# A change to a kernel

A Trainium2 kernel in Tile for eight cores. Each change is traced through the code before it is run; then its result is given, and at the end why.

## The inputs

From the reference program:

~~~python
kernel_name = 'mk_rec_standalone_d1_rec_eca47e'
def setup_float32(seed: int = 0):
    np.random.seed(seed)
    _w = jnp.asarray
    def _rec_inputs():
        import jax
        import jax.numpy as jnp
        _rk = jax.random.key(0)
        r_x = -0.000520686 + 1.00062 * jax.random.normal(jax.random.fold_in(_rk, 1), (4096, 32, 16), jnp.float32)
        return r_x
    r_x = _rec_inputs()
    def _L0_rec_setup():
        import jax, jax.numpy as jnp
        import numpy as np
        EPS = 1e-05
        ROWS, FIELDS, EMB = (4096, 32, 16)
        def _batchnorm(h, gamma, beta):
            mean = jnp.mean(h, axis=(0, 2), keepdims=True)
            var = jnp.var(h, axis=(0, 2), keepdims=True)
            return (h - mean) * jax.lax.rsqrt(var + EPS) * gamma[None, :, None] + beta[None, :, None]
        def _cin_layer(out, x, W, b, gamma, beta):
            r, _, e = x.shape
            h = jnp.einsum('rne,rfe->rnfe', out, x).reshape(r, -1, e)
            h = jnp.einsum('rce,oc->roe', h, W) + b[None, :, None]
            return _batchnorm(h, gamma, beta)
        key = jax.random.key(0)
        k = jax.random.split(key, 5)
        x = jax.random.normal(k[0], (ROWS, FIELDS, EMB), dtype=jnp.float32)
        W1 = jax.random.normal(k[1], (128, 1024), dtype=jnp.float32) * (1.0 / np.sqrt(1024))
        b1 = jax.random.normal(k[2], (128,), dtype=jnp.float32) * 0.01
        W2 = jax.random.normal(k[3], (128, 2048), dtype=jnp.float32) * (1.0 / np.sqrt(2048))
        b2 = jax.random.normal(k[4], (128,), dtype=jnp.float32) * 0.01
        g1 = jnp.ones((128,), jnp.float32)
        beta1 = jnp.zeros((128,), jnp.float32)
        g2 = jnp.ones((128,), jnp.float32)
        beta2 = jnp.zeros((128,), jnp.float32)
        return {'x': x, 'W1': W1, 'b1': b1, 'g1': g1, 'beta1': beta1, 'W2': W2, 'b2': b2, 'g2': g2, 'beta2': beta2}
    _L0_rec_all = _L0_rec_setup()
    _L0_rec_in = {k: v for k, v in _L0_rec_all.items() if k in ('W1', 'b1', 'g1', 'beta1', 'W2', 'b2', 'g2', 'beta2', )}
    del _L0_rec_all
    return {
        "r_x": r_x,
        "L0_rec_W1": _L0_rec_in["W1"],
        "L0_rec_b1": _L0_rec_in["b1"],
        "L0_rec_g1": _L0_rec_in["g1"],
        "L0_rec_beta1": _L0_rec_in["beta1"],
        "L0_rec_W2": _L0_rec_in["W2"],
        "L0_rec_b2": _L0_rec_in["b2"],
        "L0_rec_g2": _L0_rec_in["g2"],
        "L0_rec_beta2": _L0_rec_in["beta2"],
    }
def setup_inputs():
    return {k: jnp.asarray(v).astype(jnp.bfloat16) for k, v in setup_float32(0).items()}
~~~

## The kernel

This version passes the check below.

~~~python
from concourse import mybir
import concourse.bass as bass
MARKS = (0, 1, 2, 3, 8, 12, 16)
GROUPS = [(0, 1, 3), (0, 4, 3), (1, 4, 3), (2, 4, 3), (4, 5, 1), (3, 4, 3)]
POOL_GROUP = 5
ALL = [list(range(8))]
EPS = 1e-5
NTOK = 65536.0
def input_shard_spec():
    return {"r_x": (("core_a", "core_b", "hbm"), None, None)}
def kernel(tc, ins, outs):
    nc = tc.nc
    bf, f32 = mybir.dt.bfloat16, mybir.dt.float32
    A = mybir.ActivationFunctionType
    O = mybir.AluOpType
    X = mybir.AxisListType.X
    E = mybir.EngineType
    x, out = ins["r_x"], outs[0]
    diffs = set([0])
    for i, j, n in GROUPS:
        for k in range(n):
            d = (MARKS[j + k] - MARKS[i]) % 32
            diffs.add(min(d, 32 - d))
    assert diffs == set(range(17))
    with (
        tc.sbuf_pool(name="cst", bufs=1) as cp,
        tc.sbuf_pool(name="wrk", bufs=1) as wp,
        tc.tile_pool(name="dr", bufs=1, space=bass.MemoryType.DRAM) as dp,
        tc.psum_pool(name="ps", bufs=1) as pp,
        tc.manual_schedule(engines={E.PE, E.DVE, E.Activation, E.Pool, E.SP}),
    ):
        early = tc.sbuf_pool(name="early", bufs=1)
        ep = early.__enter__()
        cnt = [0]
        def psum(shape, dtype, bank):
            cnt[0] += 1
            return pp.tile(shape, dtype, name=f"ps{cnt[0]}", offset=2048 * bank)
        wz = cp.tile([128, 256], bf, name="wz")
        nc.vector.memset(wz[:], 0.0)
        def keep_warm(n, bank):
            pz = psum([128, 256], f32, bank)
            for _ in range(n):
                nc.tensor.matmul(pz[:], lhsT=wz[:, 0:128], rhs=wz[:], start=True, stop=True)
        xs = ep.tile([128, 4, 32, 16], bf, name="xs")
        xv = x.rearrange("(p a) f e -> p a (f e)", a=4)
        w1 = ep.tile([128, 1024], bf, name="w1")
        w2 = ep.tile([128, 2048], bf, name="w2")
        nc.sync.dma_start(out=xs[:, 0].rearrange("p f e -> p (f e)"), in_=xv[:, 0])
        nc.scalar.dma_start(out=w1[:], in_=ins["L0_rec_W1"][:, :])
        nc.scalar.dma_start(out=w2[:], in_=ins["L0_rec_W2"][:, :])
        nc.sync.dma_start(out=xs[:, 1:4].rearrange("p a f e -> p a (f e)"), in_=xv[:, 1:4])
        warm = cp.tile([128, 1], f32, name="warm")
        nc.vector.memset(warm[:], 1.0)
        nc.scalar.activation(out=warm[:], in_=warm[:], func=A.Sqrt)
        ident = cp.tile([128, 128], bf, name="ident")
        nc.gpsimd.memset(ident[:], 1.0)
        nc.gpsimd.affine_select(out=ident[:], in_=ident[:], compare_op=O.is_equal, fill=0.0, base=0,
                                pattern=[[-1, 128]], channel_multiplier=1)
        perm = ep.tile([128, 6, 4, 32], bf, name="perm")
        idq = ident[:].rearrange("p (q f) -> p q f", q=4)
        for n_, m in enumerate(MARKS[1:]):
            nc.vector.tensor_copy(out=perm[:, n_, :, 0 : 32 - m], in_=idq[:, :, m:32])
            nc.vector.tensor_copy(out=perm[:, n_, :, 32 - m : 32], in_=idq[:, :, 0:m])
        gb_raw = cp.tile([128, 4], bf, name="gb_raw")
        for k, nm in enumerate(("g1", "beta1", "g2", "beta2")):
            nc.sync.dma_start(out=gb_raw[:, k : k + 1], in_=ins["L0_rec_" + nm][:].unsqueeze(1))
        e16 = cp.tile([64, 128], f32, name="e16")
        nc.gpsimd.memset(e16[:], 0.0)
        for i in range(4):
            nc.gpsimd.affine_select(out=e16[:], in_=e16[:], compare_op=O.not_equal, fill=1.0, base=-16 * i,
                                    pattern=[[-1, 16], [0, 8]], channel_multiplier=1)
        mask4 = cp.tile([64, 4], f32, name="mask4")
        nc.gpsimd.memset(mask4[:], 1.0)
        nc.gpsimd.affine_select(out=mask4[:], in_=mask4[:], compare_op=O.is_ge, fill=0.0, base=0,
                                pattern=[[-16, 4]], channel_multiplier=1)
        nc.gpsimd.affine_select(out=mask4[:], in_=mask4[:], compare_op=O.is_ge, fill=0.0, base=15,
                                pattern=[[16, 4]], channel_multiplier=-1)
        m1 = cp.tile([8, 128], bf, name="m1")
        nc.gpsimd.memset(m1[:], 1.0)
        nc.gpsimd.affine_select(out=m1[:], in_=m1[:], compare_op=O.is_equal, fill=0.0, base=0,
                                pattern=[[0, 16], [1, 8]], channel_multiplier=-1)
        m2 = cp.tile([8, 4, 4, 4, 8], bf, name="m2")
        m2f = m2[:].rearrange("b j q g h -> b (j q g h)")
        nc.gpsimd.memset(m2[:], 0.0)
        for j in range(4):
            nc.gpsimd.memset(m2[:, j, :, j, :], -1.0 / NTOK)
        nc.gpsimd.affine_select(out=m2f, in_=m2f, compare_op=O.is_equal, fill=0.0, base=0,
                                pattern=[[0, 64], [1, 8]], channel_multiplier=-1)
        we = ep.tile([128, 48, 48], bf, name="we")
        w1v = w1[:].rearrange("o (u v) -> o u v", u=32)
        def wdiag(u0, v0):
            return bass.AP(we.tensor, 48 * u0 + v0, [list(we.ap[0]), [49, 32]])
        wslot, pairs = {}, [None] * 17
        n0 = 1
        for g, (i, j, n) in enumerate(GROUPS):
            for k in range(n):
                half = (MARKS[j + k] - MARKS[i]) % 32 == 16
                wslot[g, k] = 16 if half else n0
                pairs[wslot[g, k]] = (MARKS[i], MARKS[j + k])
                n0 += not half
        pairs[0] = (0, 0)
        rt = [ep.tile([128, 6, 512], bf, name=f"rt{a}") for a in range(4)]
        xt = cp.tile([128, 4, 512], bf, name="xt")
        w1t = cp.tile([128, 17, 128], bf, name="w1t")
        def xpose(dst, a):
            for k in range(4):
                for q in range(4):
                    nc.tensor.transpose(dst[32 * q : 32 * q + 32, 128 * k : 128 * k + 128], xs[:, a, :, 4 * k + q], ident[:])
        def rotmm(a, n, bank):
            t = psum([128, 512], f32, bank)
            nc.tensor.matmul(t[:], lhsT=perm[:, n].rearrange("p q f -> p (q f)"), rhs=xt[:, a], start=True, stop=True)
            return rt[a][:, n], t[:]
        psq0 = ep.tile([128, 1, 512], bf, name="psq0")
        keep_warm(10, 5)
        px = [psum([128, 1024], bf, b) for b in (7, 6)]
        xpose(px[0][:, 0:512], 0)
        nc.vector.tensor_copy(out=xt[:, 0], in_=px[0][:, 0:512])
        rots = [rotmm(0, n, n) for n in range(3)]
        xpose(px[1][:, 0:512], 1)
        rots.append(rotmm(0, 3, 3))
        nc.scalar.copy(out=rots[0][0], in_=rots[0][1])
        nc.scalar.copy(out=rots[1][0], in_=rots[1][1])
        rots.append(rotmm(0, 4, 0))
        nc.scalar.copy(out=rots[2][0], in_=rots[2][1])
        rots.append(rotmm(0, 5, 1))
        nc.vector.tensor_copy(out=we[:, 0:32, 0:32], in_=w1v)
        nc.vector.tensor_copy(out=we[:, 0:32, 32:48], in_=we[:, 0:32, 0:16])
        nc.vector.tensor_copy(out=we[:, 32:48], in_=we[:, 0:16])
        nc.vector.tensor_copy(out=xt[:, 1], in_=px[1][:, 0:512])
        xpose(px[1][:, 512:1024], 2)
        nc.vector.tensor_copy(out=xt[:, 2], in_=px[1][:, 512:1024])
        nc.scalar.copy(out=rots[3][0], in_=rots[3][1])
        xpose(px[0][:, 512:1024], 3)
        nc.scalar.copy(out=rots[4][0], in_=rots[4][1])
        xd1 = [None] + [dp.tile([4, 64, 512], bf, name=f"xd1_{a}") for a in range(1, 4)]
        xd2 = [dp.tile([32, 4, 512], bf, name=f"xd2_{a}") for a in range(4)]
        def spread(a):
            for h in range(2):
                nc.sync.dma_start(out=xd1[a][:, 32 * h : 32 * h + 32], in_=xt[:, a])
        def rotate(a):
            nc.sync.dma_start(out=rt[a][:, 0:3], in_=bass.AP(xd1[a].tensor, 512, [[64 * 512, 4], [512, 32], [1, 1536]]))
            for m in (4, 5, 6):
                nc.sync.dma_start(out=rt[a][:, m - 1], in_=xd1[a][:, MARKS[m] : MARKS[m] + 32])
        def xsrc(a, j):
            s = xd2[a][8 * j : 8 * j + 8]
            return s.rearrange("f q t -> f (q t)").unsqueeze(0).to_broadcast([16, 8, 2048])
        for b in range(4):
            pw = psum([128, 4, 128], f32, (4, 5, 6, 4)[b])
            for d in range(4 * b, 4 * b + 4):
                u, v = pairs[d]
                for n_, w_ in enumerate([(u, v), (v, u)] if d else [(0, 0)]):
                    for q in range(4):
                        nc.tensor.matmul(pw[32 * q : 32 * q + 32, d % 4], lhsT=wdiag(*w_), rhs=ident[:],
                                         start=n_ == 0, stop=n_ == (d > 0))
            nc.scalar.copy(out=w1t[:, 4 * b : 4 * b + 4], in_=pw[:])
            if b == 0:
                pw = psum([128, 128], bf, 2)
                for q in range(4):
                    nc.tensor.transpose(pw[32 * q : 32 * q + 32], wdiag(*pairs[16]), ident[:])
                nc.scalar.copy(out=w1t[:, 16], in_=pw[:])
                nc.scalar.activation(out=psq0[:, 0], in_=xt[:, 0], func=A.Square)
            if b == 3:
                nc.scalar.copy(out=xt[:, 3], in_=px[0][:, 512:1024])
        spread(1)
        spread(2)
        rotate(1)
        spread(3)
        rotate(2)
        rotate(3)
        stp = [[cp.tile([128, 10], f32, name=f"stp{l}{k}") for k in range(2)] for l in range(2)]
        for l in range(2):
            nc.gpsimd.memset(stp[l][0][:], 0.0)
            nc.gpsimd.memset(stp[l][1][:], 0.0)
            nc.gpsimd.memset(stp[l][1][:, 7:8], EPS / 8.0)
        gb = cp.tile([128, 4], f32, name="gb")
        nc.gpsimd.tensor_copy(out=gb[:], in_=gb_raw[:])
        bn = cp.tile([128, 2], f32, name="bn")
        for l in range(2):
            nc.gpsimd.tensor_scalar(out=bn[:, l : l + 1], in0=gb[:, 2 * l + 1 : 2 * l + 2], scalar1=NTOK, scalar2=None, op0=O.mult)
        b16 = cp.tile([128, 2], f32, name="b16")
        for l in range(2):
            nc.gpsimd.tensor_scalar(out=b16[:, l : l + 1], in0=gb[:, 2 * l + 1 : 2 * l + 2], scalar1=16.0, scalar2=None, op0=O.mult)
        bm = cp.tile([64, 4], f32, name="bm")
        nc.gpsimd.tensor_scalar(out=bm[:], in0=mask4[:], scalar1=bn[0:64, 0:1], scalar2=None, op0=O.mult)
        zs = {}
        def newz(l, a):
            zs[l, a] = wp.tile([128, 2048], bf, name="z", tag="z", bufs=5)
            return zs[l, a]
        def esum(z, dst, lo):
            t = wp.tile([128, 1024], bf, name="tree", tag="tree", bufs=1)
            nc.vector.tensor_tensor(out=t[lo:], in0=z[lo:, 0:1024], in1=z[lo:, 1024:2048], op=O.add)
            nc.vector.tensor_tensor(out=t[lo:, 0:512], in0=t[lo:, 0:512], in1=t[lo:, 512:1024], op=O.add)
            nc.vector.tensor_tensor(out=t[lo:, 0:256], in0=t[lo:, 0:256], in1=t[lo:, 256:512], op=O.add)
            nc.vector.tensor_tensor(out=dst, in0=t[lo:, 0:128], in1=t[lo:, 128:256], op=O.add)
        def src(a, m, n):
            return rt[a][:, m - 1 : m - 1 + n] if m else xt[:, a : a + 1]
        def sq(a):
            p = ep.tile([128, 1, 512], bf, name="psq", tag="psq", bufs=2)
            nc.scalar.activation(out=p[:, 0], in_=src(a, 0, 1)[:, 0], func=A.Square)
            return p
        def prod(a, g):
            i, j, n = GROUPS[g]
            eng = nc.gpsimd if g == POOL_GROUP else nc.vector
            p = ep.tile([128, 3, 512], bf, name="p1", tag="p1", bufs=7)
            in0 = src(a, i, 1)
            eng.tensor_tensor(out=p[:, 0:n], in0=in0.to_broadcast([128, n, 512]) if n > 1 else in0,
                              in1=src(a, j, n), op=O.mult)
            return p
        def l1mm(acc, p, d, k, first, last):
            for q in range(4):
                s = slice(32 * q, 32 * q + 32)
                nc.tensor.matmul(acc[q], lhsT=w1t[s, d, :], rhs=p[s, k, :],
                                 start=first, stop=last)
        hx, xx = {}, {}
        def load_x(a, j):
            xx[a, j] = wp.tile([128, 2048], bf, name="xx", tag="xx", bufs=8)
            nc.sync.dma_start(out=xx[a, j][:], in_=xsrc(a, j))
        def load_h(a, i):
            hx[a, i] = wp.tile([128, 2048], bf, name="hx", tag="hx", bufs=8)
            nc.sync.dma_start(out=hx[a, i][:],
                              in_=zs[0, a][16 * i : 16 * i + 16, :].unsqueeze(1).to_broadcast([16, 8, 2048]))
        def load_xh(a, part=slice(0, 8)):
            for f, n in (((load_x, 0), (load_h, 0), (load_x, 1), (load_x, 2), (load_x, 3),
                          (load_h, 1), (load_h, 2), (load_h, 3))[part]):
                f(a, n)
        sqs = {0: psq0}
        for a in range(4):
            bank = 4 * (a % 2)
            if a < 3:
                acc = psum([128, 2048], f32, bank)
                accq = [acc[:, 512 * q : 512 * q + 512] for q in range(4)]
            else:
                acc3 = [psum([128, 512], f32, bank + q) for q in range(4)]
                accq = [t[:] for t in acc3]
            ps = {0: prod(a, 0)}
            if a == 0:
                nc.vector.tensor_copy(out=rots[5][0], in_=rots[5][1])
            ps[POOL_GROUP] = prod(a, POOL_GROUP)
            for g in range(1, 5):
                ps[g] = prod(a, g)
            l1mm(accq, sqs[a], 0, 0, True, False)
            for g in range(6):
                for k in range(GROUPS[g][2]):
                    l1mm(accq, ps[g], wslot[g, k], k, False, g == 5 and k == 2)
            if a < 3:
                sqs[a + 1] = sq(a + 1)
                z = newz(0, a)
                nc.scalar.activation(out=z[:], in_=acc[:], func=A.Identity, accum_out=stp[0][0][:, a : a + 1])
                nc.scalar.activation(out=acc[:], in_=acc[:], func=A.Square, scale=1.0 / 256.0,
                                     accum_out=stp[0][1][:, a : a + 1])
        for a in range(4):
            nc.sync.dma_start(out=xd2[a][:].rearrange("f q t -> q f t"), in_=xt[:, a])
        load_xh(0, slice(0, 6))
        w2p = cp.tile([128, 4, 4, 128], bf, name="w2p")
        for i in range(4):
            nc.gpsimd.tensor_copy(out=w2p[:, i].rearrange("o j (n f) -> o j n f", n=16),
                                  in_=w2[:, 512 * i : 512 * i + 512].rearrange("o (n j f) -> o j n f", n=16, j=4))
        early.__exit__(None, None, None)
        late = tc.tile_pool(name="late", bufs=1, reuse_waits="tile")
        lp = late.__enter__()
        P2 = {}
        def prod2(a, c):
            P2[a, c] = lp.tile([128, 2048], bf, name="p2", tag="p2", bufs=16)
            eng = nc.gpsimd if c % 4 == 3 and (a, c) not in ((0, 3), (3, 11), (3, 15)) else nc.vector
            eng.tensor_tensor(out=P2[a, c][:], in0=hx[a, c // 4][:], in1=xx[a, c % 4][:], op=O.mult)
        prod2(0, 0)
        prod2(0, 1)
        def bank_sum(l, t, z, lo, col):
            n = t.shape[1]
            nc.vector.tensor_scalar(out=z[:, lo : lo + n], in0=t[:], scalar1=1.0, scalar2=0.0,
                                    op0=O.mult, op1=O.add, accum_out=stp[l][0][:, col : col + 1])
        def bank_sq(l, t, col):
            n = t.shape[1]
            junk = cp.tile([128, 512], bf, name="junk", tag="junk", bufs=2)
            nc.scalar.activation(out=junk[:, 0:n], in_=t[:], func=A.Square, scale=1.0 / 256.0,
                                 accum_out=stp[l][1][:, col : col + 1])
        z = newz(0, 3)
        pw2 = psum([128, 4, 4, 128], bf, 0)
        for i in range(4):
            for j in range(4):
                nc.tensor.transpose(pw2[:, i, j], w2p[:, i, j], ident[:])
        psel = psum([128, 512], f32, 2)
        nc.tensor.matmul(psel[:], lhsT=m1[:], rhs=m2f, start=True, stop=True)
        sel = cp.tile([128, 4, 128], bf, name="sel")
        for q in range(4):
            bank_sum(0, acc3[q], z, 512 * q, 3 + q)
            bank_sq(0, acc3[(q + 2) % 4], 3 + (q + 2) % 4)
        w2t = cp.tile([128, 4, 4, 128], bf, name="w2t")
        nc.scalar.copy(out=w2t[:].rearrange("p i j o -> p (i j o)"), in_=pw2[:].rearrange("p i j o -> p (i j o)"))
        pd = psum([128, 512], f32, 3)
        for a in range(4):
            for b in range(16):
                nc.tensor.matmul(pd[64:128, 128 * a : 128 * a + 128], lhsT=ident[:, 64:128],
                                 rhs=zs[0, a][:, 128 * b : 128 * b + 128], start=b == 0, stop=b == 15)
        def gather(dst, src_, l):
            with tc.collective(replica_groups=ALL, shared_outs=[dst[:]], sems=1) as cc:
                (recv,) = cc.sems
                n = cc.remote_dma_broadcast_einops(dst[:], src_[:], remote_sem=recv, repeat="R p f -> S p R f")
                cc.wait_inc(recv, n, acquire=[dst[:]])
        def stats_out(l):
            st = cp.tile([128, 2], f32, name=f"st{l}")
            for k in range(2):
                nc.vector.tensor_reduce(out=st[:, k : k + 1], in_=stp[l][k][:], op=O.add, axis=X)
            sta = cp.tile([128, 8, 2], f32, name=f"sta{l}")
            gather(sta, st, l)
            return sta
        def stats_in(l, sta):
            tot = cp.tile([128, 2], f32, name=f"tot{l}")
            nc.vector.tensor_reduce(out=tot[:], in_=sta[:].rearrange("p r k -> p k r"), op=O.add, axis=X)
            v = cp.tile([128, 2], f32, name=f"v{l}")
            nc.vector.scalar_tensor_tensor(out=v[:, 0:1], in0=tot[:, 0:1], scalar=1.0 / NTOK / NTOK, in1=tot[:, 0:1],
                                           op0=O.mult, op1=O.mult)
            nc.vector.tensor_scalar(out=v[:, 0:1], in0=tot[:, 1:2], scalar1=v[:, 0:1], scalar2=EPS,
                                    op0=O.subtract, op1=O.max)
            nc.scalar.activation(out=v[:, 0:1], in_=v[:, 0:1], func=A.Sqrt)
            nc.vector.reciprocal(out=v[:, 1:2], in_=v[:, 0:1])
            return tot, v[:, 1:2]
        def affine(l, tot, rstd, lo):
            ab = cp.tile([128, 3], f32, name=f"ab{l}")
            p = slice(lo, 128)
            nc.vector.tensor_scalar(out=ab[p, 2:3], in0=tot[p, 0:1], scalar1=-16.0 / NTOK, scalar2=None, op0=O.mult)
            nc.vector.tensor_scalar(out=ab[p, 0:1], in0=rstd[p], scalar1=gb[p, 2 * l : 2 * l + 1], scalar2=None, op0=O.mult)
            nc.vector.scalar_tensor_tensor(out=ab[p, 1:2], in0=ab[p, 2:3], scalar=ab[p, 0:1], in1=b16[p, l : l + 1],
                                           op0=O.mult, op1=O.add)
            return ab
        sta = stats_out(0)
        prod2(0, 2)
        tot, rstd = stats_in(0, sta)
        gate = dp.tile([128, 16], f32, name="gate")
        nc.sync.dma_start(out=gate[:], in_=sta[:].rearrange("p r k -> p (r k)"))
        load_xh(0, slice(6, 8))
        load_xh(1)
        sn4 = cp.tile([64, 2, 4], f32, name="sn4")
        nc.vector.tensor_scalar(out=sn4[:, 0], in0=mask4[:], scalar1=rstd[0:64], scalar2=gb[0:64, 0:1], op0=O.mult, op1=O.mult)
        pe_ = psum([128, 8], f32, 1)
        nc.tensor.matmul(pe_[:, 0:4], lhsT=e16[:], rhs=sn4[:, 0], start=True, stop=True)
        nc.vector.scalar_tensor_tensor(out=sn4[:, 1], in0=sn4[:, 0], scalar=tot[0:64, 0:1], in1=bm[:], op0=O.mult, op1=O.subtract)
        pe2 = psum([128, 8], f32, 0)
        nc.tensor.matmul(pe2[:, 0:4], lhsT=e16[:], rhs=sn4[:, 1], start=True, stop=True)
        sc = cp.tile([128, 2, 4], f32, name="sc")
        w2s = cp.tile([128, 4, 4, 128], bf, name="w2s")
        w2n = cp.tile([128, 4, 4, 128], bf, name="w2n")
        for i in range(4):
            nc.vector.tensor_scalar(out=w2s[:, i], in0=w2t[:, i], scalar1=pe_[:, i : i + 1], scalar2=None, op0=O.mult)
        nc.scalar.copy(out=sc[:, 1], in_=pe2[:, 0:4])
        for i in range(4):
            nc.scalar.activation(out=w2n[:, i], in_=w2t[:, i], func=A.Copy, scale=sc[:, 1, i : i + 1])
        nc.scalar.copy(out=sel[:].rearrange("p j f -> p (j f)"), in_=psel[:])
        load_xh(2)
        load_xh(3)
        for c in range(3, 8):
            prod2(0, c)
        t1 = affine(0, tot, rstd, 64)
        for c in range(8, 16):
            prod2(0, c)
        vt = cp.tile([128, 128], bf, name="vt")
        d2a = cp.tile([128, 384], bf, name="d2a")
        d2b = cp.tile([128, 128], bf, name="d2b")
        def linear(accq, a, start, stop):
            for q in range(4):
                s = slice(32 * q, 32 * q + 32)
                nc.tensor.matmul(accq[q], lhsT=vt[s, :], rhs=xt[s, a, :], start=start, stop=stop)
        def chunk(accq, a, c, q, start, stop):
            nc.tensor.matmul(accq[q], lhsT=w2s[:, c // 4, c % 4, :],
                             rhs=P2[a, c][:, 512 * q : 512 * q + 512], start=start, stop=stop)
        def evac2(acc, a):
            z = newz(1, a)
            nc.scalar.activation(out=z[:], in_=acc[:], func=A.Identity, accum_out=stp[1][0][:, a : a + 1])
            nc.scalar.activation(out=acc[:], in_=acc[:], func=A.Square, scale=1.0 / 256.0,
                                 accum_out=stp[1][1][:, a : a + 1])
        y1 = cp.tile([128, 512], bf, name="y1")
        nc.scalar.activation(out=y1[64:128], in_=pd[64:128], func=A.Identity, scale=t1[64:128, 0:1], bias=t1[64:128, 1:2])
        snd1 = cp.tile([128, 256], bf, name="snd1")
        acc = psum([128, 2048], f32, 4)
        accq = [acc[:, 512 * q : 512 * q + 512] for q in range(4)]
        for c in range(16):
            for q in range(4):
                chunk(accq, 0, c, q, c == 0, False)
            if c == 9:
                pv = psum([128, 128], f32, 1)
                for k in range(16):
                    nc.tensor.matmul(pv[:], lhsT=sel[:, k % 4, :], rhs=w2n[:, k // 4, k % 4, :], start=k == 0, stop=k == 15)
                nc.scalar.copy(out=vt[:], in_=pv[:])
                py = psum([128, 256], bf, 0)
                for b in range(4):
                    nc.tensor.transpose(py[:, 64 * b : 64 * b + 64], y1[64:128, 128 * b : 128 * b + 128], ident[64:128, 64:128])
                nc.scalar.copy(out=snd1[:], in_=py[:])
        linear(accq, 0, False, True)
        evac2(acc, 0)
        for c in range(16):
            prod2(1, c)
        rcv1 = lp.tile([128, 8, 256], bf, name="rcv1")
        rA = lp.tile([128, 8, 384], bf, name="rA")
        rB = lp.tile([128, 8, 128], bf, name="rB")
        ot = lp.tile([128, 8, 4, 192], bf, name="ot")
        ov = out.rearrange("(r p a) c -> p r (a c)", r=8, p=128)
        for a in range(1, 4):
            if a < 3:
                acc = psum([128, 2048], f32, 4 * ((a + 1) % 2))
                accq = [acc[:, 512 * q : 512 * q + 512] for q in range(4)]
            else:
                units = [(0, 512), (512, 512), (1024, 512), (1536, 256), (1792, 128), (1920, 128)]
                acc3 = [psum([128, n], f32, b) for b, (lo, n) in enumerate(units)]
                accq = [t[:] for t in acc3]
            if a < 3:
                linear(accq, a, True, False)
            else:
                def unit_linear(us):
                    for u in us:
                        lo, n = units[u]
                        p = slice(lo // 512 * 32, lo // 512 * 32 + 32)
                        nc.tensor.matmul(accq[u], lhsT=vt[p, :], rhs=xt[p, 3, lo % 512 : lo % 512 + n], start=True, stop=False)
                unit_linear(range(4))
            if a < 3:
                for c in range(16):
                    for q in range(4):
                        chunk(accq, a, c, q, False, c == 15)
                evac2(acc, a)
                for c in range(16):
                    if c == 6:
                        esum(zs[1, a - 1], d2a[:, 128 * (a - 1) : 128 * a], 0)
                    prod2(a + 1, c)
                if a == 1:
                    gather(rcv1, snd1, 0)
                    nc.gpsimd.tensor_copy(out=ot[:, :, :, 0:64], in_=rcv1[:].rearrange("p r (a c) -> p r a c", a=4))
            else:
                esum(zs[1, 2], d2a[:, 256:384], 0)
                gather(rA, d2a, 1)
                z = newz(1, 3)
                t = wp.tile([128, 1024], bf, name="tree", tag="tree", bufs=1)
                for u, (lo, n) in enumerate(units):
                    if u == 2:
                        unit_linear((4, 5))
                    if u != 1:
                        for c in range(16):
                            for v in (0, 1) if u == 0 else (u,):
                                lo, n = units[v]
                                nc.tensor.matmul(accq[v], lhsT=w2s[:, c // 4, c % 4, :], rhs=P2[3, c][:, lo : lo + n],
                                                 start=False, stop=c == 15)
                    lo, n = units[u]
                    bank_sum(1, acc3[u], z, lo, 3 + u)
                    bank_sq(1, acc3[u], (3, 4, 5, 6, 8, 9)[u])
                    if u == 5:
                        sta = stats_out(1)
                    w = n
                    d = z[:, lo : lo + n]
                    while w > 128:
                        w //= 2
                        e = t[:, 512 - w : 512]
                        nc.vector.tensor_tensor(out=e, in0=d[:, 0:w], in1=d[:, w : 2 * w], op=O.add)
                        d = e
                    if u == 0:
                        nc.vector.tensor_copy(out=t[:, 0:128], in_=d)
                    else:
                        nc.vector.tensor_tensor(out=d2b[:] if u == 5 else t[:, 0:128], in0=t[:, 0:128], in1=d, op=O.add)
        gather(rB, d2b, 2)
        tot, rstd = stats_in(1, sta)
        s2 = affine(1, tot, rstd, 0)
        bank = 0
        for r in range(8):
            for lo, hi in ((0, 2), (2, 4)) if r == 0 else ((0, 4),):
                ha = min(hi, 3)
                nc.vector.tensor_scalar(out=rA[:, r, 128 * lo : 128 * ha], in0=rA[:, r, 128 * lo : 128 * ha],
                                        scalar1=s2[:, 0:1], scalar2=s2[:, 1:2], op0=O.mult, op1=O.add)
                if hi == 4:
                    nc.vector.tensor_scalar(out=rB[:, r], in0=rB[:, r], scalar1=s2[:, 0:1], scalar2=s2[:, 1:2], op0=O.mult, op1=O.add)
                pt = psum([128, 4, 128], bf, 4 + bank % 4)
                bank += 1
                for a in range(lo, hi):
                    nc.tensor.transpose(pt[:, a], rA[:, r, 128 * a : 128 * a + 128] if a < 3 else rB[:, r], ident[:])
                nc.scalar.copy(out=ot[:, r, lo:hi, 64:192], in_=pt[:, lo:hi])
                nc.sync.dma_start(out=ov[:, r, 192 * lo : 192 * hi], in_=ot[:, r, lo:hi].rearrange("p a c -> p (a c)"))
        late.__exit__(None, None, None)
~~~

## The check

Each version is built for the chip and then run in the instruction-level simulator with its race detector on. The run must end, and the outputs must be finite and agree with the reference within bounds. A version can fail by a data race, a semaphore race, a deadlock, NaN or inf, wrong values, a read of memory that it has not written, or a refusal by the build. The simulator fills memory that was never written with NaN and refuses most reads of bytes that still belong to an earlier tile. Tile gives a tile its slot at its first write; tiles of one tag take their slots in the order in which the code first writes them, while other ready work may be reordered; a deadlock over slots is found when the kernel is built.

## Change 1, to the kernel above

~~~diff
--- before.py
+++ after.py
@@ -35,10 +35,10 @@
         def psum(shape, dtype, bank):
             cnt[0] += 1
             return pp.tile(shape, dtype, name=f"ps{cnt[0]}", offset=2048 * bank)
-        wz = cp.tile([128, 256], bf, name="wz")
+        wz = ep.tile([128, 512], bf, name="wz")
         nc.vector.memset(wz[:], 0.0)
         def keep_warm(n, bank):
-            pz = psum([128, 256], f32, bank)
+            pz = psum([128, 512], f32, bank)
             for _ in range(n):
                 nc.tensor.matmul(pz[:], lhsT=wz[:, 0:128], rhs=wz[:], start=True, stop=True)
         xs = ep.tile([128, 4, 32, 16], bf, name="xs")
@@ -111,7 +111,7 @@
             nc.tensor.matmul(t[:], lhsT=perm[:, n].rearrange("p q f -> p (q f)"), rhs=xt[:, a], start=True, stop=True)
             return rt[a][:, n], t[:]
         psq0 = ep.tile([128, 1, 512], bf, name="psq0")
-        keep_warm(10, 5)
+        keep_warm(5, 5)
         px = [psum([128, 1024], bf, b) for b in (7, 6)]
         xpose(px[0][:, 0:512], 0)
         nc.vector.tensor_copy(out=xt[:, 0], in_=px[0][:, 0:512])
@@ -130,7 +130,6 @@
         xpose(px[1][:, 512:1024], 2)
         nc.vector.tensor_copy(out=xt[:, 2], in_=px[1][:, 512:1024])
         nc.scalar.copy(out=rots[3][0], in_=rots[3][1])
-        xpose(px[0][:, 512:1024], 3)
         nc.scalar.copy(out=rots[4][0], in_=rots[4][1])
         xd1 = [None] + [dp.tile([4, 64, 512], bf, name=f"xd1_{a}") for a in range(1, 4)]
         xd2 = [dp.tile([32, 4, 512], bf, name=f"xd2_{a}") for a in range(4)]
@@ -159,14 +158,36 @@
                     nc.tensor.transpose(pw[32 * q : 32 * q + 32], wdiag(*pairs[16]), ident[:])
                 nc.scalar.copy(out=w1t[:, 16], in_=pw[:])
                 nc.scalar.activation(out=psq0[:, 0], in_=xt[:, 0], func=A.Square)
-            if b == 3:
-                nc.scalar.copy(out=xt[:, 3], in_=px[0][:, 512:1024])
+        def write2(a):
+            nc.sync.dma_start(out=xd2[a][:].rearrange("f q t -> q f t"), in_=xt[:, a])
+        def rest_of_x():
+            xpose(px[0][:, 512:1024], 3)
+            nc.scalar.copy(out=xt[:, 3], in_=px[0][:, 512:1024])
+            spread(3)
+            rotate(2)
+            rotate(3)
         spread(1)
         spread(2)
         rotate(1)
-        spread(3)
-        rotate(2)
-        rotate(3)
+        write2(0)
+        def xsrc(a, j):
+            s = xd2[a][8 * j : 8 * j + 8]
+            return s.rearrange("f q t -> f (q t)").unsqueeze(0).to_broadcast([16, 8, 2048])
+        for b in range(4):
+            pw = psum([128, 4, 128], f32, (4, 5, 6, 4)[b])
+            for d in range(4 * b, 4 * b + 4):
+                u, v = pairs[d]
+                for n_, w_ in enumerate([(u, v), (v, u)] if d else [(0, 0)]):
+                    for q in range(4):
+                        nc.tensor.matmul(pw[32 * q : 32 * q + 32, d % 4], lhsT=wdiag(*w_), rhs=ident[:],
+                                         start=n_ == 0, stop=n_ == (d > 0))
+            nc.scalar.copy(out=w1t[:, 4 * b : 4 * b + 4], in_=pw[:])
+            if b == 0:
+                pw = psum([128, 128], bf, 2)
+                for q in range(4):
+                    nc.tensor.transpose(pw[32 * q : 32 * q + 32], wdiag(*pairs[16]), ident[:])
+                nc.scalar.copy(out=w1t[:, 16], in_=pw[:])
+                nc.scalar.activation(out=psq0[:, 0], in_=xt[:, 0], func=A.Square)
         stp = [[cp.tile([128, 10], f32, name=f"stp{l}{k}") for k in range(2)] for l in range(2)]
         for l in range(2):
             nc.gpsimd.memset(stp[l][0][:], 0.0)
@@ -242,14 +263,14 @@
             for g in range(6):
                 for k in range(GROUPS[g][2]):
                     l1mm(accq, ps[g], wslot[g, k], k, False, g == 5 and k == 2)
+                if (a, g) == (0, 0):
+                    rest_of_x()
             if a < 3:
                 sqs[a + 1] = sq(a + 1)
                 z = newz(0, a)
                 nc.scalar.activation(out=z[:], in_=acc[:], func=A.Identity, accum_out=stp[0][0][:, a : a + 1])
                 nc.scalar.activation(out=acc[:], in_=acc[:], func=A.Square, scale=1.0 / 256.0,
                                      accum_out=stp[0][1][:, a : a + 1])
-        for a in range(4):
-            nc.sync.dma_start(out=xd2[a][:].rearrange("f q t -> q f t"), in_=xt[:, a])
         load_xh(0, slice(0, 6))
         w2p = cp.tile([128, 4, 4, 128], bf, name="w2p")
         for i in range(4):
@@ -329,6 +350,8 @@
         gate = dp.tile([128, 16], f32, name="gate")
         nc.sync.dma_start(out=gate[:], in_=sta[:].rearrange("p r k -> p (r k)"))
         load_xh(0, slice(6, 8))
+        for a in range(1, 4):
+            write2(a)
         load_xh(1)
         sn4 = cp.tile([64, 2, 4], f32, name="sn4")
         nc.vector.tensor_scalar(out=sn4[:, 0], in0=mask4[:], scalar1=rstd[0:64], scalar2=gb[0:64, 0:1], op0=O.mult, op1=O.mult)
~~~

### Trace

1. The hunks in order.
 - `wz` moves from `cp` to `ep` and widens to [128, 512]; `pz` becomes [128, 512] f32, still at bank 5.
 - `keep_warm(10, 5)` becomes `keep_warm(5, 5)`.
 - `xpose(px[0][:, 512:1024], 3)` leaves its early place (bank 7).
 - The `b == 3` copy into `xt[:, 3]` leaves the weight loop. `write2` and `rest_of_x` are defined. `spread(3)`, `rotate(2)` and `rotate(3)` move into `rest_of_x`. `write2(0)` is added. `xsrc` and the whole weight loop appear a second time (banks 4, 5, 6, 4 and 2; `w1t`, `psq0`).
 - `rest_of_x()` is called at `(a, g) == (0, 0)`.
 - The loop writing all of `xd2` before `load_xh(0, slice(0, 6))` goes; `write2(1..3)` comes after `load_xh(0, slice(6, 8))`.

2. Is `ep` bound when `wz` is made? `ep = early.__enter__()` stands above it, so yes. The only reader of `wz` is `keep_warm`, called long before `early.__exit__`. The memset covers `wz[:]`, all 512 columns, so `rhs=wz[:]` reads written bytes. The output is 512 fp32 = 2048 bytes, exactly one bank, which the Trainium skill gives as the limit of a matmul. `start=True, stop=True` on each trip leaves nothing accumulating, and `pz` is never read.

3. Space. The early tiles were xs 4096, w1 2048, w2 4096, perm 1536, we 4608, rt 24576, psq0 1024, psq 2048, p1 21504, which is 65536 bytes; with `wz` 66560. The late pool holds p2 65536, rcv1 4096, rA 6144, rB 2048, ot 12288, which is 90112. The late phase is the larger one and `cst` loses 512 bytes, so the peak does not rise.

4. Do shifted early addresses hurt the late tiles? If tiles are laid in order, the first p2 slot now covers `wz` and most of `xs`, the next the rest of `xs`, `w1` and part of `w2`. With `reuse_waits="tile"`, each late write waits for the accesses of the tiles beneath it. The last reader of `xs` is now the `xpose` of block 3, in the middle of a = 0; the readers of `w2` are the Pool copies into `w2p`. All come before `early.__exit__` in the code, and none needs a late tile. The waits point backward only, so no cycle arises.

5. Does `px[0]` still own bank 7 when `rest_of_x` writes its second half? Tiles made after `px` before that call: `rotmm` at banks 0, 1, 2, 3, 0, 1; `pw` at 4, 5, 6, 4 and 2, twice; `acc` for a = 0 at 0 to 3. None reaches bank 7. The next one there is `acc` for a = 1, at banks 4 to 7, first written by `l1mm(accq, sqs[1], ...)`, after the copy `nc.scalar.copy(out=xt[:, 3], in_=px[0][:, 512:1024])` in code. Its write has to wait for that read, a dependency Tile makes from the overlap.

6. Does the transpose in the middle of an accumulation clear bits of `acc`? The Trainium skill says in its PSUM page that a start clears a whole bank on the written quadrants, and that a 2-byte transpose does likewise. Here the transposes write bank 7 and the open groups are in banks 0 to 3. The clear is confined to bank 7. The first half of `px[0]` was read into `xt[:, 0]` before `rotmm` used it, and its contents are needed no more.

7. The repeated weight loop. First trip b = 0: `pw` at bank 4 follows the b = 3 `pw` of the first loop at bank 4, whose reader is the ACT copy into `w1t[:, 12:16]`; the new write waits for it. The bank 2 transposes follow the earlier bank 2 tile, read into `w1t[:, 16]`. A middle trip, b = 2, uses bank 6: `px[1]` there was fully consumed by `xt[:, 1]` and `xt[:, 2]`, and then by the first loop's tile. Last, b = 3, bank 4 follows b = 0.

 Does it disturb `rots[5]`, unread until a = 0 and held in bank 1? Banks 4, 5, 6 and 2 do not include 1. Its copy stands before the first matmul into `acc`, so that tile's slot at banks 0 to 3 is taken after the read.

 Are the values changed? `pairs`, `we` and `ident` are unwritten between the loops, so `w1t` gets the same values. Each d opens with `start` per quadrant, closes its pair before the next d, and later clears remove bits only. `psq0` is squared from the same `xt[:, 0]`. The first readers of both are in `l1mm`, after the second writes. This is redundant work only.

8. Producers for blocks 2 and 3. `rest_of_x` runs after group 0 of a = 0. Readers: `sq(2)` reads `xt[:, 2]`, written early; `prod(2, g)` reads `rt[2]`, written by `rotate(2)`; `sq(3)` is issued at the end of a = 2; `prod(3, g)` reads `rt[3]` and `xt[:, 3]`. All stand later in the code than their writes. `rotate(3)` reads `xd1[3]` rows up to 1 + 31 + 2 = 34 for the triple and `MARKS[6] + 31` = 47 for the last mark; `spread(3)` fills all 64.

9. Order on queues. PE: group 0 of `l1mm`, 16 transposes, group 1. The transposes need `xs` and `ident` only. ACT: second `psq0`, `xt[:, 3]` copy, `sq(1)`, evacuation of `acc`. The copy waits on PE up to the transposes; those wait on `prod(0, 0)`, which needs `rt[0]` planes that ACT wrote earlier. SP: `spread(1)`, `spread(2)`, `rotate(1)`, `write2(0)`, `spread(3)`, `rotate(2)`, `rotate(3)`. SP waiting at `spread(3)` delays later DMAs, but no DMA behind it is needed by group 0 of a = 0. Are the p1 slots enough? a = 0 takes 6 of 7; a = 1 waits for matmuls of a = 0, which depend on nothing in a = 1. No cycle.

10. DRAM order. `load_xh(0, slice(0, 6))` names `load_x(0, 0..3)`, `load_h(0, 0)` and `load_h(0, 1)`. It reads only `xd2[0]`, written whole by `write2(0)`: 4 × 32 × 512 elements from 128 × 512. Could it read `xd2[1]`? `xsrc(a, j)` takes `xd2[a]` with a = 0, so no. The slice 6 to 8 loads only `hx`. `write2(1)`, `write2(2)`, `write2(3)` then precede `load_xh(1)`, the first reader of `xd2[1]`. The Trainium skill says two DMAs on one queue are not ordered in completion; here the tile `xd2[a]` is written and read through tile views, so Tile places the semaphore wait. `xt` lives in `cst` and is not overwritten after `rest_of_x`, so the late `write2` still reads valid data.

11. The late writes sit behind the gate DMA on SP, which waits for `sta`. Do the statistics need anything from `xd2[1..3]`? `stats_out(0)` follows `prod2(0, 0)` and `prod2(0, 1)`, which need `hx[0, 0]`, `xx[0, 0]` and `xx[0, 1]`, loaded before the gate. The `xx` and `hx` first-write sequences are unchanged at 8 slots each; block 2 still waits for products of block 0, whose `load_h(0, 2)` and `load_h(0, 3)` precede it on SP. This closes the deadlock question.

12. Names: `write2` and `rest_of_x` close over `xd2`, `xt`, `spread`, `rotate`, `px`, all defined; the second `xsrc` equals the first. Every added operand is of a kind legal for its engine: PE writes PSUM, ACT reads PSUM, SP touches SBUF and DRAM.

13. No fault stands. The riskiest new access is the late transpose into bank 7 with its read into `xt[:, 3]`; it is closed by `acc` for a = 0 sitting at banks 0 to 3 and by a = 1 claiming bank 7 only afterwards. The doubled weight loop costs time and leaves the values alone. The forecast is a pass.

Verdict before the run: it passes the check (chance of passing: 90 in 100).

### Result

The version passed the check.

## Why change 1 passed

A near version read memory that it had not written, or went out of bounds:

~~~text
concourse.bass_interp.WorkerFailure: Worker process crashed during simulation: 1 (exit code 1), 2 (exit code 1), 3 (exit code 1), 4 (exit code 1), 5 (exit code 1), 6 (exit code 1), 7 (exit code 1), 8 (exit code 1)
Worker 1 raised RuntimeError: Attempt to read data for sbuf tensor xt_176 (id: 23) accessed memory that's uninitialized
(The other workers' errors are in this exception's `raised`, and on stderr.)
~~~

From that version to this one:

~~~diff
--- before.py
+++ after.py
@@ -189,10 +189,4 @@
                 nc.scalar.copy(out=w1t[:, 16], in_=pw[:])
                 nc.scalar.activation(out=psq0[:, 0], in_=xt[:, 0], func=A.Square)
-        spread(1)
-        spread(2)
-        rotate(1)
-        spread(3)
-        rotate(2)
-        rotate(3)
         stp = [[cp.tile([128, 10], f32, name=f"stp{l}{k}") for k in range(2)] for l in range(2)]
         for l in range(2):
~~~

The riskiest point is `xt[:, 3]`, whose only writer moved into `rest_of_x`, called once `(a, g) == (0, 0)` has issued its matmuls. Every reader has to stand after that call in the code. In this version `spread(3)` exists only inside `rest_of_x`, directly behind `nc.scalar.copy(out=xt[:, 3], in_=px[0][:, 512:1024])`, and the other readers, `sq(3)`, the a = 3 products, the late `write2(3)` and `unit_linear`, follow later.

The near version also had `spread(1)` to `rotate(3)` after the second weight loop. Its `spread(3)` there runs `nc.sync.dma_start(out=xd1[a][:, 32 * h : 32 * h + 32], in_=xt[:, a])` with a = 3 before any write of that plane. A read traced before its write has nothing to wait for. The message names `xt_176` as uninitialized, and of the six removed calls only `spread(3)` reads an unwritten plane of `xt`: planes 1 and 2 are filled by `nc.vector.tensor_copy` before the weight loops. The rule, from the message and the check, is that a DMA's read of never-written SBUF bytes is refused.

Bank 7, which holds the delayed transposes, stays free until the accumulator of a = 1, as `(4, 5, 6, 4)`, bank 2 and banks 0 to 3 avoid it.

On a chip. No chip run of this version is shown, and a pass in the simulator leaves that open.

The trace in hindsight. The forecast was right. Step 8 decided it by placing the readers of blocks 2 and 3 after their writes, though it did not trace that `spread(3)` has no earlier call; step 9's SP list does show it once, behind `write2(0)`.

Step 5 holds: no tile made between `px` and the `acc` of a = 1 reaches bank 7.

Step 9 says "those wait on `prod(0, 0)`": true only through PE program order, as group 0's matmuls precede them.

The pass settles, at the build, the doubts over slots and, in the simulator, those over the doubled weight loop and the late `write2` calls.

To carry over. When the write of one plane of a tile is moved later in a Tile kernel, list every call that reads that plane, helper calls included, and check that no copy of an old call remains ahead of the write.
